# Re-timing of the software pipeline in the attention body: next-body LayerNorm and encoder tile steps, their loads, and the ScalarE copies of transposed probabilities

A Trainium2 kernel in raw Bass, reviewed for correctness before it was run.

## The reference

~~~python
import numpy as np
import jax
import jax.numpy as jnp
def _softmax(x, axis=-1):
    return jax.nn.softmax(x, axis=axis)
def _gelu(x):
    return jax.nn.gelu(x, approximate=True)
def _silu(x):
    return jax.nn.silu(x)
def _sigmoid(x):
    return jax.nn.sigmoid(x)
def _layernorm(x, axis=-1, eps=1e-05):
    m = jnp.mean(x, axis=axis, keepdims=True)
    v = jnp.var(x, axis=axis, keepdims=True)
    return (x - m) / jnp.sqrt(v + eps)
def _scatter_add(tgt, idx, src, axis=0):
    return tgt.at[idx].add(src)
def _segment_sum(src, seg, n):
    return jax.ops.segment_sum(src, seg, n)
kernel_name = 'mk_xattn_seq_d2_seqx_r4_179072'
def setup_inputs(seed: int=0):
    np.random.seed(seed)
    _w = jnp.asarray
    def _rec_inputs():
        import jax
        import jax.numpy as jnp
        _rk = jax.random.key(seed)
        x = -0.0002928 + 1 * jax.random.normal(jax.random.fold_in(_rk, 1), (4, 512, 512), jnp.float32)
        _lenS = 512 - jax.random.randint(jax.random.fold_in(_rk, 7), (4,), 0, max(1, 512 // 4) + 1, jnp.int32)
        _lenS2 = 512 - jax.random.randint(jax.random.fold_in(_rk, 8), (4,), 0, max(1, 512 // 4) + 1, jnp.int32)
        _ctx_2048P = jax.random.normal(jax.random.fold_in(_rk, 11), (4, 16, 512), jnp.float32)
        _ctx_2048c = jax.random.dirichlet(jax.random.fold_in(_rk, 511), 0.3 * jnp.ones((16,), jnp.float32), (4, 512))
        _ctx_2048t = jnp.einsum('bsk,bkd->bsd', _ctx_2048c, _ctx_2048P)
        _ctx_2048t = _ctx_2048t * jax.lax.rsqrt(jnp.mean(jnp.square(_ctx_2048t)) + 1e-12) * 0.953939
        ctx_2048 = -1.39393e-06 + 0.999914 * (_ctx_2048t + 0.3 * jax.random.normal(jax.random.fold_in(_rk, 611), (4, 512, 512), jnp.float32))
        _validS = jnp.arange(512)[None, :] < _lenS[:, None]
        _validS2 = jnp.arange(512)[None, :] < _lenS2[:, None]
        _causal = jnp.tril(jnp.ones((512, 512), dtype=bool))
        mask_1x1xSxS2_fc1 = jnp.where(jnp.broadcast_to(_validS2[0:1, None, None, :], (1, 1, 512, 512)), 1.0, 0.0).astype(jnp.float32)
        mask_Bx1xSxS2_ff1 = jnp.where(jnp.ones((4, 1, 512, 512), dtype=bool), 1.0, 0.0).astype(jnp.float32)
        mask_BxS2_bf1 = jnp.ones((4, 512), dtype=bool)
        return (x, ctx_2048, mask_1x1xSxS2_fc1, mask_Bx1xSxS2_ff1, mask_BxS2_bf1)
    x, ctx_2048, mask_1x1xSxS2_fc1, mask_Bx1xSxS2_ff1, mask_BxS2_bf1 = _rec_inputs()
    def _L0_xattn_setup():
        import jax, jax.numpy as jnp
        import numpy as np
        H = 512
        NH = 16
        HD = H // NH
        EPS = 1e-05
        def gelu(x):
            return 0.5 * x * (1.0 + jnp.tanh(0.7978845608028654 * x * (1.0 + 0.044715 * x * x)))
        def layernorm(x, scale, bias):
            m = jnp.mean(x, axis=-1, keepdims=True)
            v = jnp.mean(jnp.square(x - m), axis=-1, keepdims=True)
            return (x - m) * jax.lax.rsqrt(v + EPS) * scale + bias
        def split_heads(x):
            b, s, _ = x.shape
            return x.reshape(b, s, NH, HD).transpose(0, 2, 1, 3)
        def merge_heads(x):
            b, nh, s, hd = x.shape
            return x.transpose(0, 2, 1, 3).reshape(b, s, nh * hd)
        def attention(q, k, v, mask):
            scores = jnp.einsum('bhqd,bhkd->bhqk', q, k) / jnp.sqrt(jnp.float32(HD))
            scores = scores * mask - 10000.0 * (1.0 - mask)
            probs = jax.nn.softmax(scores, axis=-1)
            return jnp.einsum('bhqk,bhkd->bhqd', probs, v)
        key = jax.random.key(seed)
        ks = jax.random.split(key, 16)
        b, s, t = (2, 256, 256)
        w = lambda k, i, o: jax.random.normal(k, (i, o), jnp.float32) * 0.02
        inp = {'hidden_states': jax.random.normal(ks[0], (b, s, H), jnp.float32), 'encoder_states': jax.random.normal(ks[1], (b, t, H), jnp.float32), 'ltor_mask': jnp.tril(jnp.ones((1, 1, s, s), jnp.float32)), 'cross_mask': jnp.ones((b, 1, s, t), jnp.float32), 'ln1_s': jnp.ones((H,), jnp.float32), 'ln1_b': jnp.zeros((H,), jnp.float32), 'w_qkv': w(ks[2], H, 3 * H), 'b_qkv': jnp.zeros((3 * H,), jnp.float32), 'w_ao': w(ks[3], H, H), 'b_ao': jnp.zeros((H,), jnp.float32), 'ln2_s': jnp.ones((H,), jnp.float32), 'ln2_b': jnp.zeros((H,), jnp.float32), 'w_q': w(ks[4], H, H), 'b_q': jnp.zeros((H,), jnp.float32), 'w_kv': w(ks[5], H, 2 * H), 'b_kv': jnp.zeros((2 * H,), jnp.float32), 'w_co': w(ks[6], H, H), 'b_co': jnp.zeros((H,), jnp.float32), 'ln3_s': jnp.ones((H,), jnp.float32), 'ln3_b': jnp.zeros((H,), jnp.float32), 'w1': w(ks[7], H, 4 * H), 'b1': jnp.zeros((4 * H,), jnp.float32), 'w2': w(ks[8], 4 * H, H), 'b2': jnp.zeros((H,), jnp.float32)}
        return inp
    _L0_xattn_all = _L0_xattn_setup()
    _L0_xattn_in = {k: v for k, v in _L0_xattn_all.items() if k in ('ln1_s', 'ln1_b', 'w_qkv', 'b_qkv', 'w_ao', 'b_ao', 'ln2_s', 'ln2_b', 'w_q', 'b_q', 'w_kv', 'b_kv', 'w_co', 'b_co', 'ln3_s', 'ln3_b', 'w1', 'b1', 'w2', 'b2')}
    del _L0_xattn_all
    def _L1_xattn_setup():
        import jax, jax.numpy as jnp
        import numpy as np
        D = 512
        H = 16
        HD = D // H
        INNER = 4 * D
        EPS = 1e-05
        def layer_norm(x, w, b):
            mu = jnp.mean(x, axis=-1, keepdims=True)
            var = jnp.mean(jnp.square(x - mu), axis=-1, keepdims=True)
            return (x - mu) * jax.lax.rsqrt(var + EPS) * w + b
        key = jax.random.key(seed)
        ks = jax.random.split(key, 12)
        B, LQ, LK = (4, 256, 512)
        std = 0.02
        inp = {'hidden_states': jax.random.normal(ks[0], (B, LQ, D), jnp.float32), 'encoder_hidden_states': jax.random.normal(ks[1], (B, LK, D), jnp.float32), 'encoder_attention_mask': jnp.ones((B, LK), dtype=bool), 'ln1_w': jnp.ones((D,), jnp.float32), 'ln1_b': jnp.zeros((D,), jnp.float32), 'q_w': jax.random.normal(ks[2], (D, D), jnp.float32) * std, 'q_b': jnp.zeros((D,), jnp.float32), 'k_w': jax.random.normal(ks[3], (D, D), jnp.float32) * std, 'k_b': jnp.zeros((D,), jnp.float32), 'v_w': jax.random.normal(ks[4], (D, D), jnp.float32) * std, 'v_b': jnp.zeros((D,), jnp.float32), 'cproj_w': jax.random.normal(ks[5], (D, D), jnp.float32) * std, 'cproj_b': jnp.zeros((D,), jnp.float32), 'ln2_w': jnp.ones((D,), jnp.float32), 'ln2_b': jnp.zeros((D,), jnp.float32), 'fc_w': jax.random.normal(ks[6], (D, INNER), jnp.float32) * std, 'fc_b': jnp.zeros((INNER,), jnp.float32), 'proj_w': jax.random.normal(ks[7], (INNER, D), jnp.float32) * std, 'proj_b': jnp.zeros((D,), jnp.float32)}
        return inp
    _L1_xattn_all = _L1_xattn_setup()
    _L1_xattn_in = {k: v for k, v in _L1_xattn_all.items() if k in ('ln1_w', 'ln1_b', 'q_w', 'q_b', 'k_w', 'k_b', 'v_w', 'v_b', 'cproj_w', 'cproj_b', 'ln2_w', 'ln2_b', 'fc_w', 'fc_b', 'proj_w', 'proj_b')}
    del _L1_xattn_all
    return {'x': x, 'ctx_2048': ctx_2048, 'mask_1x1xSxS2_fc1': mask_1x1xSxS2_fc1, 'mask_Bx1xSxS2_ff1': mask_Bx1xSxS2_ff1, 'mask_BxS2_bf1': mask_BxS2_bf1, 'L0_xattn_ln1_s': _L0_xattn_in['ln1_s'], 'L0_xattn_ln1_b': _L0_xattn_in['ln1_b'], 'L0_xattn_w_qkv': _L0_xattn_in['w_qkv'], 'L0_xattn_b_qkv': _L0_xattn_in['b_qkv'], 'L0_xattn_w_ao': _L0_xattn_in['w_ao'], 'L0_xattn_b_ao': _L0_xattn_in['b_ao'], 'L0_xattn_ln2_s': _L0_xattn_in['ln2_s'], 'L0_xattn_ln2_b': _L0_xattn_in['ln2_b'], 'L0_xattn_w_q': _L0_xattn_in['w_q'], 'L0_xattn_b_q': _L0_xattn_in['b_q'], 'L0_xattn_w_kv': _L0_xattn_in['w_kv'], 'L0_xattn_b_kv': _L0_xattn_in['b_kv'], 'L0_xattn_w_co': _L0_xattn_in['w_co'], 'L0_xattn_b_co': _L0_xattn_in['b_co'], 'L0_xattn_ln3_s': _L0_xattn_in['ln3_s'], 'L0_xattn_ln3_b': _L0_xattn_in['ln3_b'], 'L0_xattn_w1': _L0_xattn_in['w1'], 'L0_xattn_b1': _L0_xattn_in['b1'], 'L0_xattn_w2': _L0_xattn_in['w2'], 'L0_xattn_b2': _L0_xattn_in['b2'], 'L1_xattn_ln1_w': _L1_xattn_in['ln1_w'], 'L1_xattn_ln1_b': _L1_xattn_in['ln1_b'], 'L1_xattn_q_w': _L1_xattn_in['q_w'], 'L1_xattn_q_b': _L1_xattn_in['q_b'], 'L1_xattn_k_w': _L1_xattn_in['k_w'], 'L1_xattn_k_b': _L1_xattn_in['k_b'], 'L1_xattn_v_w': _L1_xattn_in['v_w'], 'L1_xattn_v_b': _L1_xattn_in['v_b'], 'L1_xattn_cproj_w': _L1_xattn_in['cproj_w'], 'L1_xattn_cproj_b': _L1_xattn_in['cproj_b'], 'L1_xattn_ln2_w': _L1_xattn_in['ln2_w'], 'L1_xattn_ln2_b': _L1_xattn_in['ln2_b'], 'L1_xattn_fc_w': _L1_xattn_in['fc_w'], 'L1_xattn_fc_b': _L1_xattn_in['fc_b'], 'L1_xattn_proj_w': _L1_xattn_in['proj_w'], 'L1_xattn_proj_b': _L1_xattn_in['proj_b']}
def reference(x, ctx_2048, mask_1x1xSxS2_fc1, mask_Bx1xSxS2_ff1, mask_BxS2_bf1, L0_xattn_ln1_s, L0_xattn_ln1_b, L0_xattn_w_qkv, L0_xattn_b_qkv, L0_xattn_w_ao, L0_xattn_b_ao, L0_xattn_ln2_s, L0_xattn_ln2_b, L0_xattn_w_q, L0_xattn_b_q, L0_xattn_w_kv, L0_xattn_b_kv, L0_xattn_w_co, L0_xattn_b_co, L0_xattn_ln3_s, L0_xattn_ln3_b, L0_xattn_w1, L0_xattn_b1, L0_xattn_w2, L0_xattn_b2, L1_xattn_ln1_w, L1_xattn_ln1_b, L1_xattn_q_w, L1_xattn_q_b, L1_xattn_k_w, L1_xattn_k_b, L1_xattn_v_w, L1_xattn_v_b, L1_xattn_cproj_w, L1_xattn_cproj_b, L1_xattn_ln2_w, L1_xattn_ln2_b, L1_xattn_fc_w, L1_xattn_fc_b, L1_xattn_proj_w, L1_xattn_proj_b):
    import jax
    import jax.numpy as jnp
    def _L0_xattn_ref(hidden_states, encoder_states, ltor_mask, cross_mask, ln1_s, ln1_b, w_qkv, b_qkv, w_ao, b_ao, ln2_s, ln2_b, w_q, b_q, w_kv, b_kv, w_co, b_co, ln3_s, ln3_b, w1, b1, w2, b2):
        import jax, jax.numpy as jnp
        import numpy as np
        H = 512
        NH = 16
        HD = H // NH
        EPS = 1e-05
        def gelu(x):
            return 0.5 * x * (1.0 + jnp.tanh(0.7978845608028654 * x * (1.0 + 0.044715 * x * x)))
        def layernorm(x, scale, bias):
            m = jnp.mean(x, axis=-1, keepdims=True)
            v = jnp.mean(jnp.square(x - m), axis=-1, keepdims=True)
            return (x - m) * jax.lax.rsqrt(v + EPS) * scale + bias
        def split_heads(x):
            b, s, _ = x.shape
            return x.reshape(b, s, NH, HD).transpose(0, 2, 1, 3)
        def merge_heads(x):
            b, nh, s, hd = x.shape
            return x.transpose(0, 2, 1, 3).reshape(b, s, nh * hd)
        def attention(q, k, v, mask):
            scores = jnp.einsum('bhqd,bhkd->bhqk', q, k) / jnp.sqrt(jnp.float32(HD))
            scores = scores * mask - 10000.0 * (1.0 - mask)
            probs = jax.nn.softmax(scores, axis=-1)
            return jnp.einsum('bhqk,bhkd->bhqd', probs, v)
        ln_out = layernorm(hidden_states, ln1_s, ln1_b)
        qkv = ln_out @ w_qkv + b_qkv
        q, k, v = jnp.split(qkv, 3, axis=-1)
        ctx = merge_heads(attention(split_heads(q), split_heads(k), split_heads(v), ltor_mask))
        attn_out = ctx @ w_ao + b_ao
        x = hidden_states + attn_out
        ln_out = layernorm(x, ln2_s, ln2_b)
        q = ln_out @ w_q + b_q
        kv = encoder_states @ w_kv + b_kv
        k, v = jnp.split(kv, 2, axis=-1)
        ctx = merge_heads(attention(split_heads(q), split_heads(k), split_heads(v), cross_mask))
        cross_out = ctx @ w_co + b_co
        x = x + cross_out
        ln_out = layernorm(x, ln3_s, ln3_b)
        mlp_out = gelu(ln_out @ w1 + b1) @ w2 + b2
        return x + mlp_out
    def _L1_xattn_ref(hidden_states, encoder_hidden_states, encoder_attention_mask, ln1_w, ln1_b, q_w, q_b, k_w, k_b, v_w, v_b, cproj_w, cproj_b, ln2_w, ln2_b, fc_w, fc_b, proj_w, proj_b):
        import jax, jax.numpy as jnp
        import numpy as np
        D = 512
        H = 16
        HD = D // H
        INNER = 4 * D
        EPS = 1e-05
        def layer_norm(x, w, b):
            mu = jnp.mean(x, axis=-1, keepdims=True)
            var = jnp.mean(jnp.square(x - mu), axis=-1, keepdims=True)
            return (x - mu) * jax.lax.rsqrt(var + EPS) * w + b
        B, LQ, _ = hidden_states.shape
        LK = encoder_hidden_states.shape[1]
        residual = hidden_states
        x = layer_norm(hidden_states, ln1_w, ln1_b)
        q = (x @ q_w + q_b).reshape(B, LQ, H, HD).transpose(0, 2, 1, 3)
        k = (encoder_hidden_states @ k_w + k_b).reshape(B, LK, H, HD).transpose(0, 2, 1, 3)
        v = (encoder_hidden_states @ v_w + v_b).reshape(B, LK, H, HD).transpose(0, 2, 1, 3)
        scale = 1.0 / np.sqrt(HD).astype(np.float32)
        scores = jnp.einsum('bhqd,bhkd->bhqk', q, k) * scale
        mask = encoder_attention_mask[:, None, None, :]
        mask_value = jnp.finfo(scores.dtype).min
        scores = jnp.where(mask, scores, mask_value)
        attn = jax.nn.softmax(scores, axis=-1)
        out = jnp.einsum('bhqk,bhkd->bhqd', attn, v)
        out = out.transpose(0, 2, 1, 3).reshape(B, LQ, D)
        out = out @ cproj_w + cproj_b
        hidden = out + residual
        residual = hidden
        y = layer_norm(hidden, ln2_w, ln2_b)
        y = jax.nn.gelu(y @ fc_w + fc_b, approximate=True)
        y = y @ proj_w + proj_b
        return residual + y
    x = _L0_xattn_ref(x, ctx_2048, mask_1x1xSxS2_fc1, mask_Bx1xSxS2_ff1, L0_xattn_ln1_s, L0_xattn_ln1_b, L0_xattn_w_qkv, L0_xattn_b_qkv, L0_xattn_w_ao, L0_xattn_b_ao, L0_xattn_ln2_s, L0_xattn_ln2_b, L0_xattn_w_q, L0_xattn_b_q, L0_xattn_w_kv, L0_xattn_b_kv, L0_xattn_w_co, L0_xattn_b_co, L0_xattn_ln3_s, L0_xattn_ln3_b, L0_xattn_w1, L0_xattn_b1, L0_xattn_w2, L0_xattn_b2)
    x = _L1_xattn_ref(x, ctx_2048, mask_BxS2_bf1, L1_xattn_ln1_w, L1_xattn_ln1_b, L1_xattn_q_w, L1_xattn_q_b, L1_xattn_k_w, L1_xattn_k_b, L1_xattn_v_w, L1_xattn_v_b, L1_xattn_cproj_w, L1_xattn_cproj_b, L1_xattn_ln2_w, L1_xattn_ln2_b, L1_xattn_fc_w, L1_xattn_fc_b, L1_xattn_proj_w, L1_xattn_proj_b)
    return x
_drawn_inputs = setup_inputs
def setup_inputs(seed=0):
    import zlib
    import numpy as np
    out = dict(_drawn_inputs(seed))
    spreads = {'L0_xattn_ln1_s': (1.0, 0.6),
     'L0_xattn_ln1_b': (0.0, 0.406),
     'L0_xattn_b_qkv': (0.0, 0.1),
     'L0_xattn_b_ao': (0.0, 0.1),
     'L0_xattn_ln2_s': (1.0, 0.6),
     'L0_xattn_ln2_b': (0.0, 0.8),
     'L0_xattn_b_q': (0.0, 2.0),
     'L0_xattn_b_kv': (0.0, 0.1),
     'L0_xattn_b_co': (0.0, 0.1),
     'L0_xattn_ln3_s': (1.0, 0.2),
     'L0_xattn_ln3_b': (0.0, 0.332),
     'L0_xattn_b1': (0.0, 0.1),
     'L0_xattn_b2': (0.0, 0.1),
     'L1_xattn_ln1_w': (1.0, 0.6),
     'L1_xattn_ln1_b': (0.0, 0.8),
     'L1_xattn_q_b': (0.0, 0.8),
     'L1_xattn_k_b': (0.0, 2.0),
     'L1_xattn_v_b': (0.0, 0.1),
     'L1_xattn_cproj_b': (0.0, 0.1),
     'L1_xattn_ln2_w': (1.0, 0.2),
     'L1_xattn_ln2_b': (0.0, 0.355),
     'L1_xattn_fc_b': (0.0, 0.1),
     'L1_xattn_proj_b': (0.0, 0.1)}
    factors = {'L0_xattn_w_q': 7.552, 'L1_xattn_q_w': 7.89, 'L1_xattn_k_w': 7.73}
    for name, (base, spread) in spreads.items():
        noise = np.random.default_rng([zlib.crc32(name.encode()), seed]).standard_normal(out[name].shape)
        drawn = base * np.exp(spread * noise) if base else spread * noise
        out[name] = jnp.asarray(drawn.astype(out[name].dtype))
    for name, factor in factors.items():
        out[name] = (out[name] * factor).astype(out[name].dtype)
    return out
~~~

## The kernel before

This version passed the check below.

Parts that the change does not touch are left out, as marked.

~~~python
import concourse.bass as bass
from concourse import mybir
from contextlib import ExitStack
P = 128
B, S, D = 4, 512, 512
HEADS, HD = 16, 32
HID = 4 * D
KT = D // P
TT = S // P
G = P // HD
NG = HEADS // G
EPS = 1e-5
SCALE = HD ** -0.5
MASKED = 1.7014118346046923e38
ITEMS = NG * TT * G
S_BANKS, T_BANKS, U_RING, PT_RING = 2, 2, 4, 5
LAG_T = 3
LAG_AV = LAG_T + 2
LAG_NORM = LAG_AV + KT + 1
STEPS = ITEMS + LAG_NORM + 1
UP = HID // 2 // P
SLOTS = 4
RAW = 4
PIECES = SLOTS * KT
PREFETCH = (NG - 1) * TT * G - 4
OUT_AT = [5 + part * 11 // 16 for part in range(TT * KT)]
LN_AT = [36 + 3 * t for t in range(TT)]
TILE_AT = [at + 2 for at in LN_AT] + [49, 51, 54, 56]
LOAD_AT = [LN_AT[0] - 2] * 2 + [TILE_AT[t - 2] + 1 for t in range(2, 2 * TT)]
V_AT = [ITEMS + at for at in (3, 5, 9, 10)]
def qk_at(j, which):
    if j == 1:
        return [2 * which + part // 2 for part in range(KT)]
    first = {2: 16, 3: 26, NG: ITEMS - 7}[j]
    return [first + KT * which + part for part in range(KT)]
def ge(engine, sem, value):
    if isinstance(value, int) and value <= 0:
        return
    engine.wait_ge(sem, value)
def alone(engine, held):
    engine.sem_inc(held, 1)
class Phase:
    pass
class Counts:
    def __init__(self):
        self.at = {}
    def __getitem__(self, name):
        return self.at.get(name, 0)
    def add(self, name, n):
        self.at[name] = self[name] + n
def xattn_program(nc, ins, out):
    f32, f32r, u8 = mybir.dt.float32, mybir.dt.float32r, mybir.dt.uint8
    ACT = mybir.ActivationFunctionType
    ALU = mybir.AluOpType
    x_in = ins["x"].rearrange("b s d -> (b s) d")
    ctx_in = ins["ctx_2048"].rearrange("b s d -> (b s) d")
    out_rows = out.rearrange("b s d -> (b s) d")
    mask_shared = ins["mask_1x1xSxS2_fc1"].rearrange("a b q k -> (a b q) k")
    mask_batch = ins["mask_Bx1xSxS2_ff1"].rearrange("b a q k -> (b a q) k")
    mask_keys = ins["mask_BxS2_bf1"]
    resid = [nc.dram_tensor(f"resid{i}", (B * S, D), f32, kind="Internal").ap() for i in range(6)]
    L0, L1 = "L0_xattn_", "L1_xattn_"
    def cols(name, c):
        return lambda kt: ins[name][kt * P:(kt + 1) * P, c * D:(c + 1) * D]
    def rows(name, c):
        return lambda kt: ins[name][(c * KT + kt) * P:(c * KT + kt + 1) * P, :]
    phases = []
    def attention_phase(kind, src, dst, weights, ln, bq, bk, bv, bo):
        ph = Phase()
        ph.kind, ph.src, ph.dst, ph.weights = kind, src, dst, weights
        ph.ln, ph.bq, ph.bk, ph.bv, ph.out_bias = ln, bq, bk, bv, bo
        ph.attention, ph.cross = True, kind != "self"
        ph.tiles = 2 * TT if ph.cross else TT
        ph.pro_jobs = ph.tiles + 2 + TT
        ph.resid_src = src
        phases.append(ph)
    def mlp_phase(half, src, resid_src, dst, weights, ln, b1, b2):
        ph = Phase()
        ph.kind, ph.src, ph.resid_src, ph.dst, ph.weights = "mlp", src, resid_src, dst, weights
        ph.ln, ph.b1, ph.half, ph.out_bias = ln, b1, half, b2
        ph.attention, ph.cross = False, False
        ph.tiles = TT
        ph.pro_jobs = TT
        phases.append(ph)
    attention_phase("self", x_in, resid[0],
                    [cols(L0 + "w_qkv", 0), cols(L0 + "w_qkv", 1), cols(L0 + "w_qkv", 2), cols(L0 + "w_ao", 0)],
                    (L0 + "ln1_s", L0 + "ln1_b"), (L0 + "b_qkv", 0), (L0 + "b_qkv", 4), (L0 + "b_qkv", 8),
                    L0 + "b_ao")
    attention_phase("cross", resid[0], resid[1],
                    [cols(L0 + "w_q", 0), cols(L0 + "w_kv", 0), cols(L0 + "w_kv", 1), cols(L0 + "w_co", 0)],
                    (L0 + "ln2_s", L0 + "ln2_b"), (L0 + "b_q", 0), (L0 + "b_kv", 0), (L0 + "b_kv", 4),
                    L0 + "b_co")
    for h in range(2):
        mlp_phase(h, resid[1], resid[1 + h], resid[2 + h],
                  [cols(L0 + "w1", 2 * h), cols(L0 + "w1", 2 * h + 1), rows(L0 + "w2", 2 * h), rows(L0 + "w2", 2 * h + 1)],
# ... lines 96 to 150 left out
    with ctx:
        def sb(name, shape, dt=f32):
            return ctx.enter_context(nc.sbuf_tensor(name, shape, dt))
        def sem(name):
            return ctx.enter_context(nc.semaphore(name))
# ... lines 156 to 195 left out
        bank = [ctx.enter_context(nc.psum_tensor(f"bank{i}", [P, 512], f32)) for i in range(8)]
# ... lines 197 to 247 left out
        def rb_item(j):
            return min((j + 1) * TT * G - 1 + LAG_AV - LAG_T, ITEMS - 1)
        def rb_entry(j):
            return rb_item(j) + j + 1
# ... lines 252 to 299 left out
        def _(sp):
# ... lines 301 to 344 left out
            def attention_body(ph, b, to, prev):
# ... lines 346 to 350 left out
                for n in range(STEPS):
                    for tt in range(TT):
                        if prev and n == OUT_AT[KT * tt + KT - 1] + 3:
                            store(ph, b - 1, tt, rep + (k + 2 + tt + 1 + dd))
                    if prev and n == LOAD_AT[0]:
                        all_stored(ph, b - 1)
                    for which in range(2):
# ... lines 358 to 365 left out
                    for tile in range(to[0].tiles):
                        if n == LOAD_AT[tile]:
                            load_tile(to, tile, rep, None if tile < 2 else kp + tile - 1)
                    for qt in range(TT):
# ... lines 370 to 414 left out
                store(ph, b, 2, freed(("down", 2)))
                store(ph, b, 3, freed(("down", 3)))
                if to and to[0].cross:
                    tile(6)
                    tile(7)
                    for which in range(2):
                        stack(*to, 0, which, freed(("qk", which)))
                body_end(ph, b, to)
            first = phases[0]
            load_tile((first, 0), 0, 0, None)
            load_tile((first, 0), 1, 0, None)
            for name in vec_names:
                n = ins[name].shape[0] // P
                sp.dma_start(vec_rows[vec_at[name]:vec_at[name] + n, :], ins[name].rearrange("(t p) -> t p", p=P))\
                    .then_inc(vec_loaded, 16)
            for tile_ in range(2, TT):
                load_tile((first, 0), tile_, 0, tile_ - 1)
            load_out_bias(first)
            for qt in range(TT):
                load_mask((first, 0), qt)
            for which in range(2):
                stack(first, 0, 0, which, first.tiles + which + 1)
            for ph in phases:
                bodies(sp, ph, attention_body if ph.attention else mlp_body)
        @block.gpsimd
        def _(pool):
            nc.gpsimd.memset(ident[:, :], 0.0).then_inc(const_done, 1)
            nc.gpsimd.memset(minus_half[:, :], -0.5).then_inc(const_done, 1)
            pool.wait_ge(const_done, 2)
            nc.gpsimd.affine_select(out=ident[:, :], in_=ident[:, :], compare_op=ALU.not_equal, fill=1.0, base=0,
                                    pattern=[[-1, P]], channel_multiplier=1).then_inc(const_done, 1)
            def weight_low(ph, piece):
                slot, kt = divmod(piece, KT)
                pool.wait_ge(w_hi_done, ph.base["weight"] + piece + 1)
                nc.gpsimd.tensor_tensor(w_lo[:, slot, kt, :], raw_of(ph, piece), w_hi[:, slot, kt, :].bitcast(f32),
                                        ALU.subtract).then_inc(w_lo_done, 1)
            def ln_power(ph, b, t):
                n = b * TT + (ph.base["tile_ln"] + t + 1)
                pool.wait_ge(ln_mom, n)
                alone(pool, pool_held)
                nc.gpsimd.tensor_scalar(rstd[:, t % 2, 0:1], moments[:, t % 2, 1:2], EPS, None, ALU.add).then_inc(ln_eps, 1)
                pool.wait_ge(ln_eps, n)
                nc.gpsimd.tensor_tensor(rstd[:, t % 2, 1:2], rstd[:, t % 2, 0:1], minus_half[:, :], ALU.pow).then_inc(ln_rstd, 1)
            def y_low(ph, b, t, y32):
                pool.wait_ge(y_hi_done, b * TT + (ph.base["tile_ln"] + t + 1))
                nc.gpsimd.tensor_tensor(yT_lo[:, :, t * P:(t + 1) * P], y32[:, t % 2, :, :],
                                        yT_hi[:, :, t * P:(t + 1) * P].bitcast(f32), ALU.subtract).then_inc(y_lo_done, 1)
            def spread(ph, b, j):
                group = b * NG + (ph.base["group"] + j)
                pool.wait_ge(rinv_done, group + 1)
                ge(pool, ctx_lo_done, group)
                if ph.index == 0 and j == 0:
                    pool.wait_ge(vec_turned, 1)
                alone(pool, pool_held)
                nc.gpsimd.tensor_copy(rspread[:, :].rearrange("p (n d) -> p n d", d=HD),
                                      rinv[:, :].unsqueeze(2).broadcast_to([P, TT * G, HD])).then_inc(rspread_done, 1)
            def bias_res(ph, b, tt):
                pool.wait_ge(res_loaded[tt % ph.res_slots], res_count(ph, b, tt, "res", 1))
                nc.gpsimd.tensor_tensor(res_tile(ph, tt), res_tile(ph, tt), obias[:, :], ALU.add).then_inc(res_biased, 1)
            def attention_body(ph, b, to, prev):
                for n in range(STEPS):
                    if prev and n < TT:
                        bias_res(ph, b - 1, n)
                    for t in range(TT):
                        if n == LN_AT[t]:
                            ln_power(*to, t)
                        if n == LN_AT[t] + 3:
                            y_low(*to, t, y32_of[True])
                    for j in range(NG):
                        if n == rb_step(j) - 1:
                            spread(ph, b, j)
                    if to[0] is not ph and 0 <= n - PREFETCH < 3 * KT:
                        weight_low(to[0], n - PREFETCH)
                if to[0] is not ph:
                    for tt in range(TT):
                        bias_res(ph, b, tt)
                    for piece in range(3 * KT, PIECES):
                        weight_low(to[0], piece)
            def mlp_body(ph, b, to):
                fresh = to and to[0] is not ph
                if to:
                    ln_power(*to, 0)
                    ln_power(*to, 1)
                if fresh:
                    for piece in range(KT):
                        weight_low(to[0], piece)
                for half in range(2):
                    if to and half:
                        ln_power(*to, 2)
                        ln_power(*to, 3)
                        if fresh:
                            for piece in range(KT, 2 * KT):
                                weight_low(to[0], piece)
                    for t in (2 * half, 2 * half + 1):
                        if to:
                            y_low(*to, t, y32_of[False])
                        if ph.out_bias:
                            bias_res(ph, b, t)
                if fresh:
                    for piece in range(2 * KT, PIECES):
                        weight_low(to[0], piece)
            first = phases[0]
            ln_power(first, 0, 0)
            for t in range(TT):
                if t + 1 < TT:
                    ln_power(first, 0, t + 1)
                for piece in range(t * KT, (t + 1) * KT):
                    weight_low(first, piece)
                y_low(first, 0, t, y32_of[True])
            for ph in phases:
                if ph.out_bias:
                    pool.wait_ge(bias_loaded, 16 * (ph.base["bias"] + 1))
                bodies(pool, ph, attention_body if ph.attention else mlp_body)
        @block.tensor
        def _(pe):
            mm = nc.tensor.matmul
            def three(dst, lhs, rhs, first, last):
                mm(dst, lhs[0], rhs[0], start=first, stop=False)
                mm(dst, lhs[0], rhs[1], start=False, stop=False)
                return mm(dst, lhs[1], rhs[0], start=False, stop=last)
            def bank_free(ph, rep, k):
                ge(pe, job_freed, rep + (k - 1 + freed_dd(ph)))
            def transposes(k, slot):
                for ft in range(KT):
                    ins_ = nc.tensor.transpose(job_bank_of(k)[:, ft * P:(ft + 1) * P], xin[:, slot, ft * P:(ft + 1) * P],
                                               ident[:, :])
                ins_.then_inc(job_done, 1)
            def ln_job(ph, b, t, k):
                pe.wait_ge(ln_norm, b * TT + (ph.base["tile_ln"] + t + 1))
                transposes(k, t % 2)
            def enc_job(ph, b, t, k):
                s = t % 2
                pe.wait_ge(x_loaded[s], 16 * (b * (ph.tiles // 2) + (ph.base[f"x{s}"] + TT // 2 + t // 2 + 1)))
# ... lines 548 to 635 left out
            def attention_body(ph, b, to, prev):
# ... lines 637 to 640 left out
                for n in range(STEPS):
                    j, i = divmod(n, TT * G)
                    if n < ITEMS:
                        scores(ph, b, n)
                    if 0 <= n - LAG_T < ITEMS:
                        transpose_item(ph, b, n - LAG_T)
                    values(ph, b, n, rep, k)
                    for jj in range(NG):
# ... lines 649 to 673 left out
                    for tile in range(to[0].tiles):
                        if n == TILE_AT[tile]:
                            bank_free(ph, rep, kp + tile)
                            prologue_tile(*to, tile, kp + tile)
# ... lines 678 to 742 left out
        def _(dve):
# ... lines 744 to 813 left out
                        dve.wait_ge(scores_read, item + ITEMS)
                        alone(dve, dve_held)
                    nc.vector.tensor_tensor_reduce(out=probs[:, m % U_RING, :], in0=probs[:, m % U_RING, :],
                                                   in1=maskadd[:, m // G % TT, :], scale=1.0, scalar=3.0e38,
                                                   op0=ALU.add, op1=ALU.min, accum_out=rowmin[:, m:m + 1])\
                        .then_inc(rowmin_done, 1)
            def invert(ph, b, j):
                dve.wait_ge(exp_done, b * ITEMS + (ph.base["item"] + (j + 1) * TT * G))
                if j >= 1:
                    dve.wait_ge(rspread_done, b * NG + (ph.base["group"] + j))
                nc.vector.reciprocal(rinv[:, :], rowsum[:, j * TT * G:(j + 1) * TT * G]).then_inc(rinv_done, 1)
            def normalise(ph, b, j):
                dve.wait_ge(trans_read, b * (ITEMS + NG) + (ph.base["tentry"] + rb_entry(j) + 1))
                dve.wait_ge(av_done, b * ITEMS + (ph.base["item"] + TT * G * (j + 1)))
                nc.vector.tensor_tensor(ctx32[:, :], av_bank[j % 2][:, :], ctx32[:, :], ALU.mult).then_inc(ctx_done, 1)
            def ctx_low(ph, b, j):
                name, c = ph.bv
                dve.wait_ge(ctx_hi_done, b * NG + (ph.base["group"] + j + 1))
                nc.vector.scalar_tensor_tensor(out=ctxT_lo[:, j, :], in0=ctx32[:, :], scalar=vec(name, c + j),
                                               in1=ctxT_hi[:, j, :].bitcast(f32), op0=ALU.add, op1=ALU.subtract)\
                    .then_inc(ctx_lo_done, 1)
            def add_residual(ph, b, tt, done, k):
                dve.wait_ge(job_done, done)
                if ph.out_bias:
                    dve.wait_ge(res_biased, b * TT + (ph.base["bias"] * B * TT + tt + 1))
                else:
                    dve.wait_ge(res_loaded[tt % ph.res_slots], res_count(ph, b, tt, "res", 1))
                nc.vector.tensor_tensor(res_tile(ph, tt), job_bank_of(k)[:, :], res_tile(ph, tt), ALU.add).then_inc(job_freed, 1)
            def mask_part(to, qt):
                dve.wait_ge(mask_loaded[qt], 16 * (to[1] + (to[0].base["mask"] // TT + 1)))
                nc.vector.tensor_scalar(maskadd[:, qt, :], mask[:, qt, :], 1.0, -10000.0, ALU.subtract, ALU.mult)\
                    .then_inc(mask_done, 1)
            def keys_part(to):
                dve.wait_ge(mask_loaded[TT - 1], 16 * (to[1] + (to[0].base["mask"] // TT + 1)))
                nc.vector.tensor_scalar(maskadd[:, 0, :], mask_u8, 1.0, MASKED, ALU.subtract, ALU.mult)\
                    .then_inc(mask_done, 1)
            def hidden_low(ph, b, m):
                dve.wait_ge(h_hi_done, b * UP + (ph.base["h"] + m + 1))
                nc.vector.tensor_tensor(hT_lo[:, m, :], h32[:, m % 3, :, :].rearrange("p k q -> p (k q)"),
                                        hT_hi[:, m, :].bitcast(f32), ALU.subtract).then_inc(h_lo_done, 1)
            def attention_body(ph, b, to, prev):
                rep, k = start(ph, b, prev)
                kp = pro_place(k, prev)
                group3 = ITEMS - TT * G
                for n in range(STEPS):
                    j, i = divmod(n, TT * G)
                    front(ph, b, n)
                    for tt in range(TT):
                        if prev and n == OUT_AT[KT * tt + KT - 1] + 2:
                            add_residual(ph, b - 1, tt, rep + (k + 2 + tt + 1), k + 2 + tt)
                    for which in range(2):
                        for jj in range(1, NG):
                            if n == qk_at(jj, which)[-1] + 2:
                                qk_low(ph, b, jj, which, qk_place(k, prev, jj, which))
                        if to[0].attention and n == qk_at(NG, which)[-1] + 2:
                            qk_low(*to, 0, which, kp + to[0].tiles + which)
                    for jj in range(NG):
                        if n == rb_step(jj) - 2:
                            invert(ph, b, jj)
                        if n == norm_step(jj):
                            normalise(ph, b, jj)
                        if n == norm_step(jj) + 1:
                            ctx_low(ph, b, jj)
                    for t in range(TT):
                        if n == LN_AT[t]:
                            ln_moments(*to, t)
                        if n == LN_AT[t] + 1:
                            ln_normalise(*to, t)
                        if n == LN_AT[t] + 3:
                            ln_scale(*to, t, rep + (kp + t + 1), job_bank_of(kp + t), y32_of[True])
                        if to[0].cross and n == TILE_AT[TT + t] + 1:
                            enc_low(*to, t, kp + TT + t)
                        if to[0].kind == "cross" and n == group3 + G * t + 9:
                            dve.wait_ge(rowmin_done, b * ITEMS + (ph.base["item"] + group3 + G * (t + 1)))
                            mask_part(to, t)
                    if to[0].kind == "keys" and n == ITEMS:
                        dve.wait_ge(rowmin_done, b * ITEMS + (ph.base["item"] + ITEMS))
                        keys_part(to)
                    for tt in range(TT):
                        if to[0].attention and n == min(V_AT[tt] + 2, STEPS - 1):
                            v_copy(tt, rep, kp + to[0].tiles + 2 + tt, (ph, b))
                if to[0] is not ph:
                    ko = out_place(k, to, prev)
                    for tt in range(TT):
                        add_residual(ph, b, tt, rep + (ko + tt + 1), ko + tt)
            def mlp_body(ph, b, to):
                rep, k = start(ph, b)
                order = mlp_order(to)
                def place(job):
                    return k + order.index(job)
                def down(tt):
                    kk = place(("down", tt))
                    add_residual(ph, b, tt, rep + (kk + 1), kk)
                if to:
                    for t in range(2):
                        ln_moments(*to, t)
                        ln_normalise(*to, t)
                    if to[0].kind == "keys":
                        keys_part(to)
                for m in range(UP):
                    hidden_low(ph, b, m)
                for half in range(2):
                    pair = (2 * half, 2 * half + 1)
                    if to:
                        for t in pair:
                            kk = place(("tile", t))
                            ln_scale(*to, t, rep + (kk + 1), job_bank_of(kk), y32_of[False])
                        if half == 0:
                            for t in (2, 3):
                                ln_moments(*to, t)
                                ln_normalise(*to, t)
                    for tt in pair:
                        down(tt)
                if to and to[0].cross:
                    for t in range(TT):
                        enc_low(*to, t, place(("tile", TT + t)))
                    for which in range(2):
                        qk_low(*to, 0, which, place(("qk", which)))
                    for tt in range(TT):
                        v_copy(tt, rep, place(("v", tt)))
            dve.wait_ge(vec_turned, 1)
            nc.vector.tensor_copy(vecs[:, :], av_bank[0][:, 0:vec_cols]).then_inc(vec_done, 1)
            dve.wait_ge(vec_done, 1)
            first = phases[0]
            for t in range(TT):
                ln_moments(first, 0, t)
                ln_normalise(first, 0, t)
                ln_scale(first, 0, t, t + 1, job_bank_of(t), y32_of[True])
            for qt in range(TT):
                mask_part((first, 0), qt)
            for which in range(2):
                qk_low(first, 0, 0, which, first.tiles + which)
            for tt in range(TT):
                v_copy(tt, 0, first.tiles + 2 + tt)
            for ph in phases:
                bodies(dve, ph, attention_body if ph.attention else mlp_body)
        @block.scalar
        def _(act):
            def y_high(ph, b, t, freed, y32):
                act.wait_ge(job_freed, freed)
                nc.scalar.activation(yT_hi[:, :, t * P:(t + 1) * P], y32[:, t % 2, :, :], ACT.Copy).then_inc(y_hi_done, 1)
            def enc_high(ph, b, t, rep, k):
                act.wait_ge(job_done, rep + (k + 1))
                nc.scalar.activation(encT_hi[:, :, t * P:(t + 1) * P],
                                     job_bank_of(k)[:, :].rearrange("p (k q) -> p k q", q=P), ACT.Copy)\
                    .then_inc(enc_hi_done, 1)
            def qk_high(ph, b, j, which, rep, k):
                name, c = (ph.bq, ph.bk)[which]
                act.wait_ge(job_done, rep + (k + 1))
                ge(act, stacked[which], 16 * 3 * G * (b * NG + (ph.base["qk"] + j)))
                nc.scalar.activation(qk_hi[:, which, :], job_bank_of(k)[:, :], ACT.Identity, bias=vec(name, c + j))\
                    .then_inc(qk_hi_done, 1)
            def exponent(ph, b, n):
                act.wait_ge(rowmin_done, b * ITEMS + (ph.base["item"] + n + 1))
                nc.scalar.activation(probs[:, n % U_RING, :], probs[:, n % U_RING, :], ACT.Exp, bias=rowmin[:, n:n + 1],
                                     scale=-1.0, accum_out=rowsum[:, n:n + 1]).then_inc(exp_done, 1)
            def copy_item(ph, b, n):
                e = t_entry(n)
                act.wait_ge(trans_done, b * (ITEMS + NG) + (ph.base["tentry"] + e + 1))
                if n >= PT_RING:
                    act.wait_ge(av_done, b * ITEMS + (ph.base["item"] + n - PT_RING + 1))
                nc.scalar.activation(pT[:, n % PT_RING, :, :].rearrange("p k q -> p (k q)"), trans_bank[e % T_BANKS][:, :],
                                     ACT.Copy).then_inc(trans_read, 1)
            def copy_reciprocals(ph, b, j):
                e = rb_entry(j)
                act.wait_ge(trans_done, b * (ITEMS + NG) + (ph.base["tentry"] + e + 1))
                if j >= 1:
                    act.wait_ge(ctx_lo_done, b * NG + (ph.base["group"] + j))
                nc.scalar.activation(ctx32[:, :], trans_bank[e % T_BANKS][:, :], ACT.Copy).then_inc(trans_read, 1)
            def ctx_high(ph, b, j):
                name, c = ph.bv
                act.wait_ge(ctx_done, b * NG + (ph.base["group"] + j + 1))
                nc.scalar.activation(ctxT_hi[:, j, :], ctx32[:, :], ACT.Identity, bias=vec(name, c + j))\
                    .then_inc(ctx_hi_done, 1)
            def weight_fetch(ph, piece):
                slot, kt = divmod(piece, KT)
                if piece >= RAW:
                    act.wait_ge(w_lo_done, ph.base["weight"] + piece - RAW + 1)
                act.dma_start(raw_of(ph, piece), ph.weights[slot](kt)).then_inc(w_loaded[piece % RAW], 16)
            def weight_high(ph, piece, upto):
                slot, kt = divmod(piece, KT)
                if piece + RAW - 1 < upto:
                    weight_fetch(ph, piece + RAW - 1)
                act.wait_ge(w_loaded[piece % RAW], 16 * ((ph.base["weight"] + piece) // RAW + 1))
                nc.scalar.activation(w_hi[:, slot, kt, :], raw_of(ph, piece), ACT.Copy).then_inc(w_hi_done, 1)
            def weight_run(ph, first, upto):
                for piece in range(first, min(first + RAW - 1, upto)):
                    weight_fetch(ph, piece)
                for piece in range(first, upto):
                    weight_high(ph, piece, upto)
            def attention_body(ph, b, to, prev):
                rep, k = start(ph, b, prev)
                kp = pro_place(k, prev)
                dd = freed_dd(ph)
                group3 = ITEMS - TT * G
                fresh = to[0] is not ph
                for n in range(STEPS):
                    j, i = divmod(n, TT * G)
                    m = n - LAG_T - 1
                    if 0 <= m < ITEMS:
                        copy_item(ph, b, m)
                    if 1 <= n <= ITEMS:
                        exponent(ph, b, n - 1)
                    for jj in range(NG):
                        if n == rb_step(jj) + 1:
                            copy_reciprocals(ph, b, jj)
                        if n == norm_step(jj):
                            ctx_high(ph, b, jj)
                    if fresh and n == PREFETCH:
                        act.wait_ge(job_done, rep + kp)
                        for which in range(2):
                            act.wait_ge(stacked[which], 16 * 3 * G * (ph.base["qk"] + B * NG))
                        for piece in range(RAW - 1):
                            weight_fetch(to[0], piece)
                    if fresh and 0 <= n - PREFETCH < 3 * KT:
                        weight_high(to[0], n - PREFETCH, 3 * KT)
                    for which in range(2):
                        for jj in range(1, NG):
                            if n == qk_at(jj, which)[-1] + 1:
                                qk_high(ph, b, jj, which, rep, qk_place(k, prev, jj, which))
                        if to[0].attention and n == qk_at(NG, which)[-1] + 1:
                            if fresh:
                                act.wait_ge(w_lo_done, to[0].base["weight"] + 3 * KT)
                            qk_high(*to, 0, which, rep, kp + to[0].tiles + which)
                    for t in range(TT):
                        if n == LN_AT[t] + 3:
                            y_high(*to, t, rep + (kp + t + 1 + dd), y32_of[True])
                        if to[0].cross and n == TILE_AT[TT + t]:
                            enc_high(*to, t, rep, kp + TT + t)
                if fresh:
                    act.wait_ge(job_done, rep + (out_place(k, to, prev) + TT))
                    weight_run(to[0], 3 * KT, PIECES)
            def mlp_body(ph, b, to):
                rep, k = start(ph, b)
                order = mlp_order(to)
                fresh = to and to[0] is not ph
                def hidden_high(m):
                    act.wait_ge(job_freed_act, b * UP + (ph.base["afree"] + m + 1))
                    nc.scalar.activation(hT_hi[:, m, :], h32[:, m % 3, :, :].rearrange("p k q -> p (k q)"), ACT.Copy)\
                        .then_inc(h_hi_done, 1)
                for m in range(UP):
                    act.wait_ge(job_done, rep + (k + m + 1))
                    if m >= 3:
                        act.wait_ge(h_lo_done, b * UP + (ph.base["h"] + m - 2))
                    nc.scalar.activation(h32[:, m % 3, :, :].rearrange("p k q -> p (k q)"), job_bank_of(k + m)[:, :],
                                         ACT.Gelu_apprx_tanh, bias=vec(ph.b1, ph.half * UP + m)).then_inc(job_freed_act, 1)
                    if m >= 1:
                        hidden_high(m - 1)
                hidden_high(UP - 1)
                for half in range(2):
                    if fresh:
                        weight_run(to[0], half * KT, (half + 1) * KT)
                    if to:
                        for t in (2 * half, 2 * half + 1):
                            y_high(*to, t, mlp_freed(ph, b, order, order.index(("tile", t)))[1], y32_of[False])
                if fresh:
                    if to[0].cross:
                        for t in range(TT):
                            enc_high(*to, t, rep, k + order.index(("tile", TT + t)))
                    act.wait_ge(job_done, rep + (k + order.index(("down", 3)) + 1))
                    weight_run(to[0], 2 * KT, 3 * KT)
                    if to[0].attention:
                        for which in range(2):
                            qk_high(*to, 0, which, rep, k + order.index(("qk", which)))
                    weight_run(to[0], 3 * KT, PIECES)
            first = phases[0]
            weight_run(first, 0, KT)
            act.wait_ge(vec_done, 1)
            for t in range(TT):
                y_high(first, 0, t, t + 1, y32_of[True])
                weight_run(first, (t + 1) * KT, min((t + 2) * KT, PIECES))
            for which in range(2):
                qk_high(first, 0, 0, which, 0, first.tiles + which)
            for ph in phases:
                bodies(act, ph, attention_body if ph.attention else mlp_body)
_INS = ['x', 'ctx_2048', 'mask_1x1xSxS2_fc1', 'mask_Bx1xSxS2_ff1', 'mask_BxS2_bf1',
        'L0_xattn_ln1_s', 'L0_xattn_ln1_b', 'L0_xattn_w_qkv', 'L0_xattn_b_qkv', 'L0_xattn_w_ao', 'L0_xattn_b_ao',
        'L0_xattn_ln2_s', 'L0_xattn_ln2_b', 'L0_xattn_w_q', 'L0_xattn_b_q', 'L0_xattn_w_kv', 'L0_xattn_b_kv',
        'L0_xattn_w_co', 'L0_xattn_b_co', 'L0_xattn_ln3_s', 'L0_xattn_ln3_b', 'L0_xattn_w1', 'L0_xattn_b1',
        'L0_xattn_w2', 'L0_xattn_b2', 'L1_xattn_ln1_w', 'L1_xattn_ln1_b', 'L1_xattn_q_w', 'L1_xattn_q_b',
        'L1_xattn_k_w', 'L1_xattn_k_b', 'L1_xattn_v_w', 'L1_xattn_v_b', 'L1_xattn_cproj_w', 'L1_xattn_cproj_b',
        'L1_xattn_ln2_w', 'L1_xattn_ln2_b', 'L1_xattn_fc_w', 'L1_xattn_fc_b', 'L1_xattn_proj_w', 'L1_xattn_proj_b']
def kernel(**inputs):
    import numpy as _np
    import concourse.bacc as _bacc
    from concourse import mybir as _mybir
    from concourse.bass_utils import run_bass_kernel_spmd as _run
    nc = _bacc.Bacc("TRN2", target_bir_lowering=False, num_devices=1)
    arrays, aps = {}, {}
    for name in _INS:
        a = _np.ascontiguousarray(inputs[name])
        arrays[f"in_{name}"] = a
        aps[name] = nc.dram_tensor(f"in_{name}", a.shape, _mybir.dt.from_np(a.dtype), kind="ExternalInput").ap()
    out = nc.dram_tensor("out_0", (B, S, D), _mybir.dt.float32, kind="ExternalOutput").ap()
# ... lines 1108 to 1111 left out
~~~

## The change

The change re-spaces the work done for the next body inside the attention loop, so that the LayerNorm normalise has a step more of slack after the moments and the first two input tiles are fetched well ahead of use. LayerNorm tiles start at steps 36, 39, 44 and 47, normalise two steps later and scale four steps later, with the encoder tiles following. ScalarE also copies each transposed probability tile out of PSUM in the same step in which TensorE makes it, one step earlier than before, so the value matmuls wait less.

~~~diff
--- before.py
+++ after.py
@@ -23,11 +23,11 @@
 RAW = 4
 PIECES = SLOTS * KT
 PREFETCH = (NG - 1) * TT * G - 4
 OUT_AT = [5 + part * 11 // 16 for part in range(TT * KT)]
-LN_AT = [36 + 3 * t for t in range(TT)]
-TILE_AT = [at + 2 for at in LN_AT] + [49, 51, 54, 56]
-LOAD_AT = [LN_AT[0] - 2] * 2 + [TILE_AT[t - 2] + 1 for t in range(2, 2 * TT)]
+LN_AT = [36, 39, 44, 47]
+TILE_AT = [at + 3 for at in LN_AT] + [51, 54, 56, 58]
+LOAD_AT = [24, 24] + [TILE_AT[t - 2] + 1 for t in range(2, 2 * TT)]
 V_AT = [ITEMS + at for at in (3, 5, 9, 10)]
 def qk_at(j, which):
     if j == 1:
         return [2 * which + part // 2 for part in range(KT)]
@@ -477,9 +477,9 @@
                         bias_res(ph, b - 1, n)
                     for t in range(TT):
                         if n == LN_AT[t]:
                             ln_power(*to, t)
-                        if n == LN_AT[t] + 3:
+                        if n == LN_AT[t] + 4:
                             y_low(*to, t, y32_of[True])
                     for j in range(NG):
                         if n == rb_step(j) - 1:
                             spread(ph, b, j)
@@ -876,11 +876,11 @@
                             ctx_low(ph, b, jj)
                     for t in range(TT):
                         if n == LN_AT[t]:
                             ln_moments(*to, t)
-                        if n == LN_AT[t] + 1:
+                        if n == LN_AT[t] + 2:
                             ln_normalise(*to, t)
-                        if n == LN_AT[t] + 3:
+                        if n == LN_AT[t] + 4:
                             ln_scale(*to, t, rep + (kp + t + 1), job_bank_of(kp + t), y32_of[True])
                         if to[0].cross and n == TILE_AT[TT + t] + 1:
                             enc_low(*to, t, kp + TT + t)
                         if to[0].kind == "cross" and n == group3 + G * t + 9:
@@ -1008,9 +1008,9 @@
                 group3 = ITEMS - TT * G
                 fresh = to[0] is not ph
                 for n in range(STEPS):
                     j, i = divmod(n, TT * G)
-                    m = n - LAG_T - 1
+                    m = n - LAG_T
                     if 0 <= m < ITEMS:
                         copy_item(ph, b, m)
                     if 1 <= n <= ITEMS:
                         exponent(ph, b, n - 1)
@@ -1035,9 +1035,9 @@
                             if fresh:
                                 act.wait_ge(w_lo_done, to[0].base["weight"] + 3 * KT)
                             qk_high(*to, 0, which, rep, kp + to[0].tiles + which)
                     for t in range(TT):
-                        if n == LN_AT[t] + 3:
+                        if n == LN_AT[t] + 4:
                             y_high(*to, t, rep + (kp + t + 1 + dd), y32_of[True])
                         if to[0].cross and n == TILE_AT[TT + t]:
                             enc_high(*to, t, rep, kp + TT + t)
                 if fresh:
~~~

## The check

The check is the build for the chip, then a run in the instruction-level simulator with its race detector on. The run must end, and the outputs must be finite and agree with the reference within bounds. The ways it can end:

A. it passes
B. a data race: two accesses to the same memory (SBUF, PSUM or DRAM) that nothing orders, a PSUM bank conflict among them
C. a semaphore race: a wait that different increments can meet, or an increment or clear that is not ordered with a wait and can change what the wait sees
D. deadlock or hang: instructions wait on each other for ever, whether the build finds the cycle, the simulator stops, or the run times out
E. NaN or inf turns up in an output or on the way
F. wrong values: finite, but they differ from the reference by more than the check allows
G. a read of memory that was never written or still holds another tile's data, or an access out of bounds
H. the build refuses the kernel: no space, an operand or instruction that the hardware rules do not allow, or a check of the builder such as low-precision accumulation
I. the chip stops the program with an error

## The review, before the run

Constants: `ITEMS` = 64, `LAG_T` = 3, `LAG_AV` = 5, `STEPS` = 75. The definitions of `rb_step`, `norm_step` and `t_entry`, and most TensorE waits, are left out and inferred from what is visible.

**LayerNorm chain, safe.**
- For t = 0, VectorE runs moments at 36 and normalise at 38. TensorE transposes at 39. VectorE scale, `y_high` and `y_low` all come at 40.
- Every consumer waits on its producer's semaphore, `ln_mom`, `ln_rstd`, `ln_norm`, `job_done`, `job_freed` and `y_hi_done` among them.
- The two-slot rings `rstd`, `moments` and `y32` hold: tile 2 starts at 44, after tile 0 and tile 1 finish at 40 and 43.

**Loads, safe.** `LOAD_AT` is now [24, 24, 40, 43, 48, 51, 52, 55]. Stores of the previous body are issued at 10, 12, 15 and 18, before `all_stored` at 24. Tiles from 2 on still wait for the job that last read their slot.

**Tile 7 against the next q job, safe.**
- `TILE_AT[7]` = 58, while `qk_at(NG, 0)` covers 57..60, so job kp+8 starts before job kp+7.
- With two job banks they use different banks. `job_done` still rises in order, at 58 and then at 60.
- `bank_free` for kp+8 needs job kp+6 freed, which VectorE does at 57 from ScalarE's step 56. There is no cycle.
- The k job starts at 61, after `enc_low` of tile 7 at 59.

**pT ring, safe.** `copy_item` still waits for `av_done` of item n-5. In step s that is issued on TensorE in step s as well.

**Transpose banks, least trusted.** Item transposes and reciprocal transposes share `trans_bank[e % T_BANKS]` with two banks, and one counter, `trans_read`, releases them. A counter names the entry read only if ScalarE reads entries in number order.

`rb_item(0)` = min(15 + 2, 63) = 17, so `rb_entry(0)` = 18. Item 17 is entry 17, item 18 is entry 19 and item 19 is entry 20. TensorE therefore makes the reciprocal entry in step 20, after item 17. This gives `rb_step(0)` = 20 and agrees with `if n == rb_step(jj) + 1: copy_reciprocals(ph, b, jj)`.

- Before: ScalarE step 21 ran `copy_item(17)` and then `copy_reciprocals(0)`, which is entries 17, 18. Step 22 read entry 19.
- After: with `m = n - LAG_T`, step 20 reads entry 17 and step 21 first runs `copy_item(18)`, entry 19. It then runs `exponent(20)`, and only then `copy_reciprocals(0)`, entry 18. The reciprocal copy was not moved with the item copy.

With numbers: after entry 17, `trans_read` is 18, which lets TensorE write entry 19 into bank 1. ScalarE reads entry 19 and `trans_read` becomes 19.

Entry 20 reuses bank 0 and should need entry 18 to have been read. That is a wait for 19, and the read of entry 19 has now met it. Its other wait, `exp_done` for item 19, was met in ScalarE step 20.

So TensorE's step 22 transpose may write bank 0 while ScalarE still has to read the reciprocals there, with `exponent(20)` in between. Nothing orders that write with that read.

The same swap occurs for j = 1 (entry 36 before 35) and j = 2 (entry 53 before 52). For j = 3 no item follows, so that case is unharmed.

`normalise` waits for `rb_entry(j) + 1`, which the wrong copy can also meet. It runs several steps later, probably ordered through later exponents.

The inversion does not deadlock: entry 18 is already made when ScalarE waits for entry 19. `trans_read` is incremented by ScalarE alone, in program order, so there is no semaphore race by itself. Without a detector, the reciprocals could be replaced by probabilities and the values would be wrong. The race should be reported first, in the first self-attention body. The PSUM page of the Trainium skill says the chip does not arbitrate such accesses to one bank.

Shapes, dtypes and allocations do not change.

Chances: A 6%, B 79%, C 4%, D 4%, E 1%, F 4%, G 1%, H 0.5%, I 0.5%.

Forecast: B

## The result

The version failed with a data race.

~~~text
PsumBankConflict: PSUM bank conflict (core 0): PE WRITE(bank2) and the earlier Activation READ(bank2) both use PSUM bank 2, partitions 0-31, and nothing orders them: the earlier instruction is Activation instruction #82 and engine PE is only synchronized with Activation instructions through #80. Two engines may not access one 2048-byte PSUM bank within the same 32-partition quadrant at the same time, reads included and whether or not their bytes overlap (here partitions 0-127 on Activation and 0-127 on PE): the bank is one single-ported RAM per partition and the hardware does not arbitrate. On trn2 the NEFF runs to completion and NRT reports TRAINIUM_NC_ERROR_TYPE_PSUM_COLLISION (NRT_EXEC_COMPLETED_WITH_ERR, code 1004), a colliding read can return corrupted data and a colliding Activation or DVE write is mostly dropped; measured for every pairing of a PE write, an Activation read or write and a DVE read or write in one block, clean across quadrants and across banks. Order the two with a semaphore wait, or put them on different banks. (neuron-cc's scheduler fences such pairs, in a pass concourse does not run; Tile serializes the accesses to each PSUM bank.)
Prior Instruction I-23101 : ACT Activation wait:S[trans_done]>=19 out=[dt.float32@ctx32_set:[[512, 128], [1, 512]]] in=[dt.float32@bank2_set:[[512, 128], [1, 512]], 0, 1, 0] func=ActivationFunctionType.Copy  update:S[trans_read]++1
Current Instruction I-4199 :  PE Matmult wait:S[trans_read]>=19 out=[dt.float32@bank2_set:[[512, 128], [1, 128]]] in=[dt.float32@ident_set:[[128, 128], [1, 128]], dt.float32@probs_set+1536:[[2048, 128], [1, 128]]] start_tensor_calc=True stop_tensor_calc=True is_transpose=True tile_size=(128, 128) tile_position=(0, 0) 
~~~

## The repair

A later version passed the same check. Against the failing version:

~~~diff
--- before.py
+++ after.py
@@ -1003,26 +1003,27 @@
                     weight_high(ph, piece, upto)
             def attention_body(ph, b, to, prev):
                 rep, k = start(ph, b, prev)
                 kp = pro_place(k, prev)
                 dd = freed_dd(ph)
                 group3 = ITEMS - TT * G
                 fresh = to[0] is not ph
                 for n in range(STEPS):
                     j, i = divmod(n, TT * G)
+                    for jj in range(NG):
+                        if n == rb_step(jj) + 1:
+                            copy_reciprocals(ph, b, jj)
                     m = n - LAG_T
                     if 0 <= m < ITEMS:
                         copy_item(ph, b, m)
                     if 1 <= n <= ITEMS:
                         exponent(ph, b, n - 1)
                     for jj in range(NG):
-                        if n == rb_step(jj) + 1:
-                            copy_reciprocals(ph, b, jj)
                         if n == norm_step(jj):
                             ctx_high(ph, b, jj)
                     if fresh and n == PREFETCH:
                         act.wait_ge(job_done, rep + kp)
                         for which in range(2):
                             act.wait_ge(stacked[which], 16 * 3 * G * (ph.base["qk"] + B * NG))
                         for piece in range(RAW - 1):
                             weight_fetch(to[0], piece)
                     if fresh and 0 <= n - PREFETCH < 3 * KT:
~~~

## Which parts matter

Each of these was run through the same check:

- only the part of the repair at lines 1012 to 1012 (from `m = n - LAG_T`) of the failing version: failed with a data race ("PsumBankConflict: PSUM bank conflict (core 0): Activation READ(bank2) and the earlier PE WRITE(bank2) both use PSUM bank 2, partitions 0-31, and nothing orders them: the earlier instruction is PE instruction #300 and engine Activation is only synchronized with PE instructions through #292. Two engines may not access one 2048-byte PSUM bank within the same 32-partition quadrant at the same time, reads included and whether or not their bytes overlap (here partitions 0-127 on PE and 0-127 on Activation): the bank is one single-ported RAM per partition and t")
- only the part of the repair at lines 1018 to 1019 (from `if n == rb_step(jj) + 1:`) of the failing version: deadlocked ("DeadlockException: Deadlock detected! / simulate(): machine quiescent with 13 timeline(s) still parked — deadlock: /   core 0 I-17315: parked on SemWait { wait: SyncWait { sync_type: semaphore, id: 132, ant_name: Some("scores_done"), wait_mode: sem_ge_imm, wait_value: Some(39), wait_reg: None }, receive_overhead_ns: 11 }")

## Why

**The fault.** The change moves ScalarE's item copy one step earlier, with `m = n - LAG_T`. It leaves `if n == rb_step(jj) + 1: copy_reciprocals(ph, b, jj)` behind it in the same step. Both copies read `trans_bank[e % T_BANKS]`, and both bump the one counter `trans_read`. A wait on that counter names a particular entry only while ScalarE reads entries in number order.

**The count, for the first body and group 0.**
- `rb_item(0)` = 17, so `rb_entry(0)` = 18. Items 17, 18 and 19 are entries 17, 19 and 20.
- `rb_step` is left out. Step 20 for `rb_step(0)` is inferred from entry 18 coming right after item 17, which TensorE transposes in step 20.
- Before the change, ScalarE's step 21 read entry 17 and then entry 18.
- After it, step 20 reads entry 17. Step 21 runs `copy_item(18)` (entry 19), `exponent(20)`, then `copy_reciprocals` (entry 18).
- The nineteenth increment of `trans_read` should mean that entry 18 was read. It now means that entry 19 was read.

**The message agrees.** The prior instruction waits for `trans_done` 19 and writes `ctx32_set`, so it is the copy of entry 18. The current one is a transpose out of `probs_set+1536`, ring slot 3, which item 19 uses. It waits for `trans_read` 19 and writes bank 2, which entries 18 and 20 share. TensorE is synchronised through Activation #80 and the read is #82. That gap of two fits the order item copy, exponent, reciprocal copy.

**The repair.** It moves the `copy_reciprocals` loop ahead of `m = n - LAG_T`. Step 21 then reads entry 18 before entry 19, and the old waits name the right reads again. This is a real ordering, not a silenced check. The earlier item copy and all the new `LN_AT`, `TILE_AT`, `LOAD_AT` and `+ 4` timings remain in the version that passed. So the new timings are not the fault, and the earlier item copy passes once the reciprocal copy stands ahead of it.

**The two halves need each other.**
- With only the insertion, each reciprocal entry is copied twice. The second copy waits only for `trans_done` 19, long met, while `trans_read` 19 has already let TensorE write entry 20 into bank 2. That fits the reported Activation read after an earlier PE write. Its instruction lines are not printed, so the exact pair is inferred.
- With only the removal, reciprocal entries are never read. Going by the printed wait (entry 20 waits for 19), entry e waits for a count of e - 1. The loss of entry 18 can be borne. After entry 35 is lost too, entry 36 (item 34, TensorE's step 37) needs 35, and the reads of entries 0 to 35 give only 34. In code order TensorE has issued scores 37 by then and has not reached scores 38. With one `scores_done` increment per item (that line is left out), a wait for 39 therefore stays parked, as the tool prints. The other twelve waiters are not shown.

**Not settled.** Groups 1 and 2 have the same swap by arithmetic, but the run stopped at the first conflict. It is also not shown whether `normalise`, whose `trans_read` wait the wrong copy can meet, raced on `ctx32` as well.

## On a chip

By the tool message and the PSUM page of the Trainium skill, a TensorE write that overlaps a ScalarE read in one bank and quadrant raises a collision error (status 1004), and the read can return wrong data. If the write landed wholly before the read, the reciprocals would simply be replaced by probabilities, as the code shows. Whether the timing on a chip would bring either about was not run.

## The review in hindsight

The review forecast B and named the pair that the tool reported. The deciding step was to list ScalarE's reads by entry number before and after the change: "step 21 first runs `copy_item(18)`, entry 19", then "only then `copy_reciprocals(0)`, entry 18". It then asked which increment meets the wait for 19. The message confirms the count and the bank sharing, and its gap of two instruction numbers fits the exponent in between.

Its statement that the inversion does not deadlock was not contradicted, but the run stopped at the bank conflict and so did not test it further. One place was left open rather than closed: the `ctx32` read in `normalise` was called "probably ordered through later exponents". The lines shown do not prove that, and no run settles it.

## What to carry to other kernels

When one counter releases a ring that several kinds of work share, a wait names an entry only if the reader consumes entries in exactly the order in which the writer numbers them. When one kind of consumer is moved by a step, list the entry numbers in the reader's new program order around every place where another kind is interleaved. Check that the other consumers still fall in number order there, and that each entry still gives exactly one increment of the counter: in the runs here a doubled read raced and a missing one deadlocked.
